# A change to a kernel

A Trainium2 kernel in Tile for eight cores. Each change is traced through the code before it is run; then its result is given, and at the end why.

## The inputs

From the reference program:

~~~python
kernel_name = 'mk_seq_preln_d1_jaxref_r8_2bed22'
~~~

The reference program's inputs, by name, type and shape, before any split over the cores:

~~~text
L0_attn_x: bfloat16 [2, 2048, 128]
L0_attn_in_proj_w: bfloat16 [128, 512]
L0_attn_conv_w: bfloat16 [256, 4]
L0_attn_conv_b: bfloat16 [256]
L0_attn_x_proj_w: bfloat16 [256, 40]
L0_attn_dt_proj_w: bfloat16 [8, 256]
L0_attn_dt_proj_b: bfloat16 [256]
L0_attn_A_log: bfloat16 [256, 16]
L0_attn_D: bfloat16 [256]
L0_attn_out_proj_w: bfloat16 [256, 128]
L0_attn_ln_g: bfloat16 [128]
L0_attn_ln_b: bfloat16 [128]
L0_ffn_centroids: bfloat16 [8, 128]
L0_ffn_gamma: bfloat16 [8, 128]
L0_ffn_beta: bfloat16 [8, 128]
L0_ffn_W1: bfloat16 [8, 512, 128]
L0_ffn_b1: bfloat16 [8, 512]
L0_ffn_W2: bfloat16 [8, 128, 512]
L0_ffn_b2: bfloat16 [8, 128]
~~~

## The kernel

This version passes the check below.

~~~python
from concourse import mybir
import concourse.bass as bass
F32 = mybir.dt.float32
BF = mybir.dt.bfloat16
U32 = mybir.dt.uint32
AF = mybir.ActivationFunctionType
OP = mybir.AluOpType
RG = [list(range(8))]
NCH = 4
TC = 512
TL = 64
PAD = 32
EPS = 1e-5
NEG = -1e30
def input_shard_spec():
    return {
        "L0_attn_dt_proj_w": (None, "core_b"),
        "L0_attn_dt_proj_b": ("core_b",),
        "L0_attn_A_log": ("core_b", "hbm"),
        "L0_attn_D": ("core_b",),
    }
def kernel(tc, ins, outs):
    nc = tc.nc
    V, S, G, PE, SY = nc.vector, nc.scalar, nc.gpsimd, nc.tensor, nc.sync
    I = {k[3:]: v[tuple(slice(None) for _ in v.shape)] for k, v in ins.items()}
    out = outs[0][:, :, :]
    from contextlib import ExitStack
    with ExitStack() as st:
        P = st.enter_context(tc.sbuf_pool(name="const", bufs=1))
        W = st.enter_context(tc.sbuf_pool(name="work", bufs=2))
        DR = st.enter_context(tc.tile_pool(name="dr", bufs=1, space=bass.MemoryType.DRAM))
        PJ = st.enter_context(tc.psum_pool(name="pj", bufs=2))
        YP = st.enter_context(tc.psum_pool(name="yp", bufs=1))
        TR = st.enter_context(tc.psum_pool(name="tr", bufs=1))
        HP = st.enter_context(tc.psum_pool(name="hp", bufs=3))
        MO = st.enter_context(tc.psum_pool(name="mo", bufs=1))
        pid = SY.partition_id()
        pida = S.partition_id()
        xt = P.tile([128, NCH, 128], BF, name="xt")
        xv = I["attn_x"].rearrange("b (c r t) d -> b r t c d", c=NCH, r=8)
        for b in range(2):
            SY.dma_start(out=xt[b * 64:(b + 1) * 64, :, :], in_=xv[b, bass.ds(pid, 1)].squeeze(0))
        bb = (pid >> 1) & 1
        bo = 1 - bb
        ab = (pida >> 1) & 1
        ao = 1 - ab
        ah = pida & 1
        wuz = P.tile([128, 3, 128], BF, name="wuz")
        ipw = I["attn_in_proj_w"].rearrange("c (z b d) -> c z b d", z=2, b=2)
        SY.dma_start(out=wuz[:, 0:2, :].unsqueeze(2), in_=ipw[:, :, bass.ds(bb, 1), :])
        SY.dma_start(out=wuz[:, 2:3, :], in_=ipw[:, 0, bass.ds(bo, 1), :])
        cwb = P.tile([128, 2, 512], BF, name="cwb")
        cwv = I["attn_conv_w"].rearrange("(b d) k -> b (d k)", b=2)
        SY.dma_start(out=cwb[:, 0, :], in_=cwv[bass.ds(bb, 1), :].broadcast_to((128, 512)))
        SY.dma_start(out=cwb[:, 1, :], in_=cwv[bass.ds(bo, 1), :].broadcast_to((128, 512)))
        rows = P.tile([32, 128], BF, name="rows")
        V.memset(rows[:], 0.0)
        cbv = I["attn_conv_b"].rearrange("(b d) -> b d", b=2)
        S.dma_start(out=rows[2:3, :], in_=cbv[bass.ds(ab, 1), :])
        S.dma_start(out=rows[3:4, :], in_=cbv[bass.ds(ao, 1), :])
        S.dma_start(out=rows[0:1, :], in_=I["attn_ln_g"].unsqueeze(0))
        S.dma_start(out=rows[1:2, :], in_=I["attn_ln_b"].unsqueeze(0))
        wx = P.tile([128, 2, 40], BF, name="wx")
        xpw = I["attn_x_proj_w"].rearrange("(b d) c -> b d c", b=2)
        S.dma_start(out=wx[:, 0:1, :], in_=xpw[bass.ds(ab, 1)].rearrange("b d c -> d b c"))
        S.dma_start(out=wx[:, 1:2, :], in_=xpw[bass.ds(ao, 1)].rearrange("b d c -> d b c"))
        SY.dma_start(out=rows[4:5, :], in_=I["attn_dt_proj_b"].unsqueeze(0))
        SY.dma_start(out=rows[5:6, :], in_=I["attn_D"].unsqueeze(0))
        SY.dma_start(out=rows[6:14, :], in_=I["ffn_gamma"][:, :])
        SY.dma_start(out=rows[14:22, :], in_=I["ffn_beta"][:, :])
        SY.dma_start(out=rows[22:30, :], in_=I["ffn_centroids"][:, :])
        alog = P.tile([128, 8], BF, name="alog")
        SY.dma_start(out=alog[:], in_=I["attn_A_log"][:, :])
        dtw = P.tile([16, 128], BF, name="dtw")
        SY.dma_start(out=dtw[0:8, :], in_=I["attn_dt_proj_w"][:, :])
        SY.dma_start(out=dtw[8:16, :], in_=I["attn_dt_proj_w"][:, :])
        wo = P.tile([128, 2, 128], BF, name="wo")
        SY.dma_start(out=wo[:], in_=I["attn_out_proj_w"].rearrange("(b d) m -> d b m", b=2))
        mb = P.tile([8, 8, 512], BF, name="mb")
        V.memset(mb[:], NEG)
        b2 = P.tile([8, 128], BF, name="b2")
        SY.dma_start(out=b2[:], in_=I["ffn_b2"][:, :])
        for e in range(8):
            SY.dma_start(out=mb[e:e + 1, e, :], in_=I["ffn_b1"][e:e + 1, :])
        w1r = P.tile([128, 32, 128], BF, name="w1r")
        SY.dma_start(out=w1r[:], in_=I["ffn_W1"].rearrange("e (k f) d -> f (e k) d", k=4))
        w2r = P.tile([128, 8, 512], BF, name="w2r")
        SY.dma_start(out=w2r[:], in_=I["ffn_W2"].rearrange("e d f -> d e f"))
        idf = P.tile([128, 128], F32, name="idf")
        idb = P.tile([128, 128], BF, name="idb")
        G.memset(idf[:], 1.0)
        G.affine_select(out=idf[:], in_=idf[:], compare_op=OP.is_equal, fill=0.0, base=0,
                        pattern=[[-1, 128]], channel_multiplier=1)
        V.tensor_copy(idb[:], idf[:])
        nh = P.tile([128, 8], F32, name="nh")
        G.memset(nh[:], -0.5)
        iot = P.tile([128, 8], F32, name="iot")
        iou = P.tile([128, 8], mybir.dt.int32, name="iou")
        G.iota(iou[:], pattern=[[1, 8]], base=0, channel_multiplier=0)
        V.tensor_copy(iot[:], iou[:])
        msk = P.tile([16, 1], F32, name="msk")
        G.memset(msk[:], -1.0)
        G.affine_select(out=msk[:], in_=msk[:], compare_op=OP.is_ge, fill=0.0, base=-8,
                        pattern=[[0, 1]], channel_multiplier=1)
        st6 = P.tile([128, NCH, 6], F32, name="st6")
        mv = P.tile([128, NCH, 2], F32, name="mv")
        for c in range(NCH):
            V.bn_stats(st6[:, c, :], xt[:, c, :])
        for c in range(NCH):
            V.bn_aggr(mv[:, c, :], st6[:, c, :])
        rs = P.tile([128, 2, NCH], F32, name="rs")
        V.tensor_scalar(rs[:, 0, :], mv[:, :, 1], 1.0 + EPS, EPS * EPS, OP.mult, OP.add)
        V.tensor_scalar(rs[:, 1, :], mv[:, :, 1], EPS, None, OP.add)
        rr = P.tile([128, 2, NCH], F32, name="rr")
        G.tensor_tensor(rr[:].rearrange("p a c -> p (a c)"), rs[:].rearrange("p a c -> p (a c)"), nh[:], OP.pow)
        xh = P.tile([128, NCH, 128], F32, name="xh")
        for c in range(NCH):
            V.tensor_scalar(xh[:, c, :], xt[:, c, :], mv[:, c, 0:1], rr[:, 0, c:c + 1], OP.subtract, OP.mult)
        pc = P.tile([128, 32], F32, name="pc")
        pps = TR.tile([128, 32], BF, name="pps", tag="tr")
        PE.transpose(pps[:], rows[:], idb[0:32, 0:32])
        V.tensor_copy(pc[:], pps[:])
        LNG, LNB, CB, DTB, DD = pc[:, 0:1], pc[:, 1:2], pc[:, 2:4], pc[:, 4:5], pc[:, 5:6]
        GAM, BET, CEN = pc[:, 6:14], pc[:, 14:22], pc[:, 22:30]
        wk = P.tile([128, 2, 4, 128], BF, name="wk")
        for s, src in ((0, 0), (1, 2)):
            V.tensor_tensor(wk[:, s, :, :], wuz[:, src, :].unsqueeze(1).broadcast_to((128, 4, 128)),
                            cwb[:, s, :].rearrange("p (d k) -> p k d", k=4), OP.mult)
        wxx = P.tile([128, 2, 32], BF, name="wxx")
        V.tensor_copy(wxx[:, :, 0:8], wx[:, :, 0:8])
        V.tensor_copy(wxx[:, :, 8:16], wx[:, :, 0:8])
        pidv = V.partition_id()
        vh = pidv & 1
        V.tensor_copy(wxx[:, :, 16:32].rearrange("p b (s n) -> p b s n", s=2),
                      wx[:, :, 8:40].rearrange("p b (s h n) -> p b s h n", s=2, h=2)[:, :, :, bass.ds(vh, 1), :].squeeze(3))
        am = P.tile([128, 8], F32, name="am")
        S.activation(am[:], alog[:], AF.Exp)
        V.tensor_scalar(am[:], am[:], -1.0, None, OP.mult)
        ddg = P.tile([128, 128], BF, name="ddg")
        dh = P.tile([128, 1], F32, name="dh")
        V.tensor_scalar(dh[:], DD, 0.5, None, OP.mult)
        V.tensor_scalar(ddg[:], idb[:], dh[:], None, OP.mult)
        xb = P.tile([128, PAD + NCH * TC], BF, name="xb")
        V.memset(xb[:, 0:PAD], 0.0)
        xs = P.tile([128, NCH, 2, 4, TL], BF, name="xs")
        with tc.collective(replica_groups=RG, shared_outs=[xb[:, PAD:]], sems=NCH) as cc:
            for c in range(NCH):
                tp = TR.tile([128, 128], F32, name="tp", tag="tr")
                PE.transpose(tp[:], xh[:, c, :], idf[:])
                V.tensor_scalar(xs[:, c], tp[:].rearrange("p (a t) -> p a t", a=2).unsqueeze(2).broadcast_to((128, 2, 4, TL)),
                                LNG, LNB, OP.mult, OP.add)
            for c in range(NCH):
                dst = xb[:, PAD + c * TC:PAD + (c + 1) * TC].rearrange("p (r t) -> p r t", r=8)
                inc = cc.remote_dma_broadcast_einops(dst, xs[:, c].rearrange("p a x t -> p (a x) t"), remote_sem=cc.sems[c],
                                                     rearrange="R p S f -> S p R f")
                cc.wait_inc(cc.sems[c], inc, acquire=[xb[:, PAD + c * TC:PAD + (c + 1) * TC]])
        xv1 = P.tile([128, NCH, 128], F32, name="xv1")
        for c in range(NCH):
            V.tensor_scalar(xv1[:, c, :], xt[:, c, :], mv[:, c, 0:1], rr[:, 1, c:c + 1], OP.subtract, OP.mult)
            G.tensor_tensor(xv1[:, c, :], xv1[:, c, :], xt[:, c, :], OP.add)
        uo = P.tile([128, NCH, TC], BF, name="uo")
        ux = P.tile([128, NCH, TC], BF, name="ux")
        zs = P.tile([128, NCH, TC], F32, name="zs")
        for c in range(NCH):
            for s, dst in ((0, uo), (1, ux)):
                ps = PJ.tile([128, TC], F32, name="ps", tag="pj")
                for k in range(4):
                    o = PAD + c * TC - 3 + k
                    PE.matmul(ps[:], wk[:, s, k, :], xb[:, o:o + TC], start=(k == 0), stop=(k == 3))
                S.activation(dst[:, c, :], ps[:], AF.Silu, bias=CB[:, s:s + 1])
        for c in range(NCH):
            ps = PJ.tile([128, TC], F32, name="ps", tag="pj")
            PE.matmul(ps[:], wuz[:, 1, :], xb[:, PAD + c * TC:PAD + (c + 1) * TC], start=True, stop=True)
            S.activation(zs[:, c, :], ps[:], AF.Silu)
        dbc = P.tile([32, NCH, TC], BF, name="dbc")
        dtk = P.tile([16, NCH, TC], BF, name="dtk")
        bc = []
        de = P.tile([128, NCH, TC], F32, name="de")
        du = P.tile([128, NCH, TC], BF, name="du")
        for c in range(NCH):
            ps = PJ.tile([32, TC], F32, name="psx", tag="pj")
            PE.matmul(ps[:], wxx[:, 0, :], uo[:, c, :], start=True, stop=False)
            PE.matmul(ps[:], wxx[:, 1, :], ux[:, c, :], start=False, stop=True)
            V.tensor_copy(dbc[:, c, :], ps[:])
            V.scalar_tensor_tensor(dtk[:, c, :], dbc[0:16, c, :], msk[:], ps[0:16, :], OP.mult, OP.add)
            bc.append(W.tile([128, 16, TC], BF, name="bc"))
            scr = DR.tile([16, TC], BF, name=f"scr{c}")
            SY.dma_start(out=scr[:], in_=dbc[16:32, c, :])
            for s in range(2):
                SY.dma_start(out=bc[c][:, s * 8:s * 8 + 8, :], in_=scr[s * 8:s * 8 + 8, :].unsqueeze(0).broadcast_to((128, 8, TC)))
            ps2 = PJ.tile([128, TC], F32, name="psd", tag="pj")
            PE.matmul(ps2[:], dtw[:], dtk[:, c, :], start=True, stop=True)
            S.activation(de[:, c, :], ps2[:], AF.Softplus, bias=DTB)
            V.tensor_tensor(du[:, c, :], de[:, c, :], uo[:, c, :], OP.mult)
        w1t = P.tile([128, 8, 512], BF, name="w1t")
        w2t = P.tile([128, 32, 128], BF, name="w2t")
        for e in range(8):
            t1 = TR.tile([128, 512], BF, name="t1", tag="tr")
            for k in range(4):
                PE.transpose(t1[:, k * 128:(k + 1) * 128], w1r[:, e * 4 + k, :], idb[:])
            nc.any.tensor_copy(w1t[:, e, :], t1[:])
            t2 = TR.tile([128, 512], BF, name="t2", tag="tr")
            for k in range(4):
                PE.transpose(t2[:, k * 128:(k + 1) * 128], w2r[:, e, k * 128:(k + 1) * 128], idb[:])
            nc.any.tensor_copy(w2t[:, e * 4:e * 4 + 4, :].rearrange("p k d -> p (k d)"), t2[:])
        ys = P.tile([128, NCH, 8, TL], BF, name="ys")
        yr = P.tile([128, NCH, 8, TL], BF, name="yr")
        fs_ = P.tile([128, NCH, 128], BF, name="fs_")
        fin = P.tile([128, NCH, 8, 128], BF, name="fin")
        ov = out.rearrange("b (c r t) d -> c b t r d", c=NCH, r=8)
        with tc.collective(replica_groups=RG, shared_outs=[yr[:], fin[:]], sems=2 * NCH) as cc:
            hprev = None
            for c in range(NCH):
                yp = YP.tile([128, TC], F32, name="yp")
                PE.matmul(yp[:], ddg[:], uo[:, c, :], start=True, stop=False)
                hcur = []
                for n in range(8):
                    da = W.tile([128, TC], F32, name="da", bufs=6)
                    db = W.tile([128, TC], BF, name="db", bufs=6)
                    h = W.tile([128, TC], BF, name="h", bufs=12)
                    q = W.tile([128, TC], BF, name="q", bufs=4)
                    S.activation(da[:], de[:, c, :], AF.Exp, scale=am[:, n:n + 1])
                    V.tensor_tensor(db[:], du[:, c, :], bc[c][:, n, :], OP.mult)
                    init = 0.0 if c == 0 else hprev[n][:, TC - 1:TC]
                    V.tensor_tensor_scan(h[:], da[:], db[:], init, OP.mult, OP.add)
                    G.tensor_tensor(q[:], h[:], bc[c][:, 8 + n, :], OP.mult)
                    PE.matmul(yp[:], idb[:], q[:], start=False, stop=(n == 7))
                    hcur.append(h)
                hprev = hcur
                V.tensor_tensor(ys[:, c].rearrange("p s t -> p (s t)"), yp[:], zs[:, c, :], OP.mult)
                inc = cc.remote_dma_broadcast_einops(yr[:, c], ys[:, c], remote_sem=cc.sems[c], rearrange="R p S f -> S p R f")
                cc.wait_inc(cc.sems[c], inc, acquire=[yr[:, c]])
                po = MO.tile([128, 128], F32, name="po", tag="mo")
                for a in range(2):
                    for k in range(4):
                        PE.matmul(po[a * 64:(a + 1) * 64, :], yr[:, c, 4 * a + k, :], wo[:, k // 2, :], start=(k == 0), stop=(k == 3))
                x1 = W.tile([128, 128], F32, name="x1")
                V.tensor_tensor(x1[:], po[:], xv1[:, c, :], OP.add)
                s6 = W.tile([128, 6], F32, name="s6")
                m2 = W.tile([128, 2], F32, name="m2")
                V.bn_stats(s6[:], x1[:])
                V.bn_aggr(m2[:], s6[:])
                r2 = W.tile([128, 2], F32, name="r2")
                V.tensor_scalar(r2[:, 0:1], m2[:, 1:2], 1.0 + EPS, EPS * EPS, OP.mult, OP.add)
                V.tensor_scalar(r2[:, 1:2], m2[:, 1:2], EPS, None, OP.add)
                r3 = W.tile([128, 2], F32, name="r3")
                G.tensor_tensor(r3[:], r2[:], nh[:, 0:2], OP.pow)
                f = W.tile([128, 128], F32, name="f")
                V.tensor_scalar(f[:], x1[:], m2[:, 0:1], r3[:, 1:2], OP.subtract, OP.mult)
                fb = W.tile([128, 128], BF, name="fb")
                V.tensor_scalar(fb[:], x1[:], m2[:, 0:1], r3[:, 0:1], OP.subtract, OP.mult)
                V.tensor_tensor(x1[:], x1[:], f[:], OP.add)
                tp = TR.tile([128, 128], F32, name="tpf", tag="tr")
                PE.transpose(tp[:], f[:], idf[:])
                fT = W.tile([128, 128], F32, name="fT")
                V.tensor_copy(fT[:], tp[:])
                sc = TR.tile([128, 8], F32, name="sc", tag="tr")
                PE.matmul(sc[:], fT[:], CEN, start=True, stop=True)
                scs = W.tile([128, 8], F32, name="scs")
                V.tensor_copy(scs[:], sc[:])
                mx = W.tile([128, 8], F32, name="mx")
                V.max(mx[:], scs[:])
                ix = W.tile([128, 8], U32, name="ix")
                V.max_index(ix[:], mx[:], scs[:])
                ixf = W.tile([128, 1], F32, name="ixf")
                V.tensor_copy(ixf[:], ix[:, 0:1])
                oh = W.tile([128, 8], BF, name="oh")
                V.tensor_scalar(oh[:], iot[:], ixf[:], None, OP.is_equal)
                al = W.tile([128, 1], F32, name="al")
                S.activation(al[:], mx[:, 0:1], AF.Exp, scale=-1.0)
                V.tensor_scalar(al[:], al[:], 1.0, None, OP.add)
                V.reciprocal(al[:], al[:])
                ohp = TR.tile([8, 128], BF, name="ohp", tag="tr")
                PE.transpose(ohp[:], oh[:], idb[:])
                ohT = W.tile([8, 128], BF, name="ohT")
                V.tensor_copy(ohT[:], ohp[:])
                fbp = TR.tile([128, 128], BF, name="fbp", tag="tr")
                PE.transpose(fbp[:], fb[:], idb[:])
                fbT = W.tile([128, 128], BF, name="fbT")
                V.tensor_copy(fbT[:], fbp[:])
                hd = W.tile([128, 32, 128], BF, name="hd")
                mo = MO.tile([128, 128], F32, name="mop", tag="mo")
                PE.matmul(mo[:], ohT[:], b2[:], start=True, stop=False)
                for e in range(8):
                    he = W.tile([128, 128], BF, name="he")
                    V.tensor_scalar(he[:], fbT[:], GAM[:, e:e + 1], BET[:, e:e + 1], OP.mult, OP.add)
                    hp = HP.tile([128, 4, 128], F32, name="hp")
                    for k in range(4):
                        PE.matmul(hp[:, k, :], w1t[:, e, k * 128:(k + 1) * 128], he[:], start=True, stop=False)
                        PE.matmul(hp[:, k, :], mb[:, e, k * 128:(k + 1) * 128], ohT[:], start=False, stop=True)
                    S.activation(hd[:, e * 4:e * 4 + 4, :], hp[:], AF.Relu)
                for j in range(32):
                    PE.matmul(mo[:], hd[:, j, :], w2t[:, j, :], start=False, stop=(j == 31))
                V.scalar_tensor_tensor(fs_[:, c, :], mo[:], al[:], x1[:], OP.mult, OP.add)
                inc = cc.remote_dma_broadcast_einops(fin[:, c], fs_[:, c], remote_sem=cc.sems[NCH + c], repeat="R p f -> S p R f")
                cc.wait_inc(cc.sems[NCH + c], inc, acquire=[fin[:, c]])
                for b in range(2):
                    SY.dma_start(out=ov[c, b], in_=fin[b * 64:(b + 1) * 64, c])
~~~

## The check

Each version is built for the chip and then run in the instruction-level simulator with its race detector on. The run must end, and the outputs must be finite and agree with the reference within bounds. A version can fail by a data race, a semaphore race, a deadlock, NaN or inf, wrong values, a read of memory that it has not written, or a refusal by the build. The simulator fills memory that was never written with NaN and refuses most reads of bytes that still belong to an earlier tile. Tile gives a tile its slot at its first write; tiles of one tag take their slots in the order in which the code first writes them, while other ready work may be reordered; a deadlock over slots is found when the kernel is built.

## Change 1, to the kernel above

~~~diff
--- before.py
+++ after.py
@@ -12,6 +12,7 @@
 PAD = 32
 EPS = 1e-5
 NEG = -1e30
+LOOK = 4
 def input_shard_spec():
     return {
         "L0_attn_dt_proj_w": (None, "core_b"),
@@ -29,22 +30,51 @@
         P = st.enter_context(tc.sbuf_pool(name="const", bufs=1))
         W = st.enter_context(tc.sbuf_pool(name="work", bufs=2))
         DR = st.enter_context(tc.tile_pool(name="dr", bufs=1, space=bass.MemoryType.DRAM))
-        PJ = st.enter_context(tc.psum_pool(name="pj", bufs=2))
+        PJ = st.enter_context(tc.psum_pool(name="pj", bufs=3))
         YP = st.enter_context(tc.psum_pool(name="yp", bufs=1))
         TR = st.enter_context(tc.psum_pool(name="tr", bufs=1))
-        HP = st.enter_context(tc.psum_pool(name="hp", bufs=3))
+        HP = st.enter_context(tc.psum_pool(name="hp", bufs=2))
         MO = st.enter_context(tc.psum_pool(name="mo", bufs=1))
+        xb = P.tile([128, PAD + NCH * TC], BF, name="xb")
+        wt = P.tile([128, 8, 1024], BF, name="wt")
+        ys = P.tile([128, NCH, 8, TL], BF, name="ys")
+        yr = P.tile([128, NCH, 8, TL], BF, name="yr")
+        fs_ = P.tile([128, NCH, 128], BF, name="fs_")
+        fin = P.tile([128, NCH, 8, 128], BF, name="fin")
+        st.enter_context(tc.manual_schedule())
+        cc = st.enter_context(tc.collective(replica_groups=RG, shared_outs=[xb[:, PAD:], wt[:], yr[:], fin[:]], sems=3 * NCH + 1))
+        SX, SW, SYR, SF = cc.sems[0:NCH], cc.sems[NCH], cc.sems[NCH + 1:2 * NCH + 1], cc.sems[2 * NCH + 1:3 * NCH + 1]
+        idf = P.tile([128, 128], F32, name="idf")
+        G.memset(idf[:], 1.0)
+        G.affine_select(out=idf[:], in_=idf[:], compare_op=OP.is_equal, fill=0.0, base=0,
+                        pattern=[[-1, 128]], channel_multiplier=1)
+        nh = P.tile([128, 8], F32, name="nh")
+        G.memset(nh[:], -0.5)
+        iot = P.tile([128, 8], F32, name="iot")
+        iou = P.tile([128, 8], mybir.dt.int32, name="iou")
+        G.iota(iou[:], pattern=[[1, 8]], base=0, channel_multiplier=0)
+        msk = P.tile([16, 1], F32, name="msk")
+        G.memset(msk[:], -1.0)
+        G.affine_select(out=msk[:], in_=msk[:], compare_op=OP.is_ge, fill=0.0, base=-8,
+                        pattern=[[0, 1]], channel_multiplier=1)
         pid = SY.partition_id()
         pida = S.partition_id()
         xt = P.tile([128, NCH, 128], BF, name="xt")
         xv = I["attn_x"].rearrange("b (c r t) d -> b r t c d", c=NCH, r=8)
-        for b in range(2):
-            SY.dma_start(out=xt[b * 64:(b + 1) * 64, :, :], in_=xv[b, bass.ds(pid, 1)].squeeze(0))
+        SY.dma_start(out=xt[0:64, :, :], in_=xv[0, bass.ds(pid, 1)].squeeze(0))
+        S.dma_start(out=xt[64:128, :, :], in_=xv[1, bass.ds(pida, 1)].squeeze(0))
         bb = (pid >> 1) & 1
         bo = 1 - bb
         ab = (pida >> 1) & 1
         ao = 1 - ab
-        ah = pida & 1
+        rowa = P.tile([4, 128], BF, name="rowa")
+        rows = P.tile([32, 128], BF, name="rows")
+        V.memset(rows[:], 0.0)
+        cbv = I["attn_conv_b"].rearrange("(b d) -> b d", b=2)
+        S.dma_start(out=rowa[0:1, :], in_=I["attn_ln_g"].unsqueeze(0))
+        S.dma_start(out=rowa[1:2, :], in_=I["attn_ln_b"].unsqueeze(0))
+        S.dma_start(out=rowa[2:3, :], in_=cbv[bass.ds(ab, 1), :])
+        S.dma_start(out=rowa[3:4, :], in_=cbv[bass.ds(ao, 1), :])
         wuz = P.tile([128, 3, 128], BF, name="wuz")
         ipw = I["attn_in_proj_w"].rearrange("c (z b d) -> c z b d", z=2, b=2)
         SY.dma_start(out=wuz[:, 0:2, :].unsqueeze(2), in_=ipw[:, :, bass.ds(bb, 1), :])
@@ -53,55 +83,40 @@
         cwv = I["attn_conv_w"].rearrange("(b d) k -> b (d k)", b=2)
         SY.dma_start(out=cwb[:, 0, :], in_=cwv[bass.ds(bb, 1), :].broadcast_to((128, 512)))
         SY.dma_start(out=cwb[:, 1, :], in_=cwv[bass.ds(bo, 1), :].broadcast_to((128, 512)))
-        rows = P.tile([32, 128], BF, name="rows")
-        V.memset(rows[:], 0.0)
-        cbv = I["attn_conv_b"].rearrange("(b d) -> b d", b=2)
-        S.dma_start(out=rows[2:3, :], in_=cbv[bass.ds(ab, 1), :])
-        S.dma_start(out=rows[3:4, :], in_=cbv[bass.ds(ao, 1), :])
-        S.dma_start(out=rows[0:1, :], in_=I["attn_ln_g"].unsqueeze(0))
-        S.dma_start(out=rows[1:2, :], in_=I["attn_ln_b"].unsqueeze(0))
         wx = P.tile([128, 2, 40], BF, name="wx")
         xpw = I["attn_x_proj_w"].rearrange("(b d) c -> b d c", b=2)
-        S.dma_start(out=wx[:, 0:1, :], in_=xpw[bass.ds(ab, 1)].rearrange("b d c -> d b c"))
-        S.dma_start(out=wx[:, 1:2, :], in_=xpw[bass.ds(ao, 1)].rearrange("b d c -> d b c"))
+        SY.dma_start(out=wx[:, 0:1, :], in_=xpw[bass.ds(bb, 1)].rearrange("b d c -> d b c"))
+        SY.dma_start(out=wx[:, 1:2, :], in_=xpw[bass.ds(bo, 1)].rearrange("b d c -> d b c"))
+        alog = P.tile([128, 8], BF, name="alog")
+        S.dma_start(out=alog[:], in_=I["attn_A_log"][:, :])
         SY.dma_start(out=rows[4:5, :], in_=I["attn_dt_proj_b"].unsqueeze(0))
         SY.dma_start(out=rows[5:6, :], in_=I["attn_D"].unsqueeze(0))
+        dtw = P.tile([16, 128], BF, name="dtw")
+        SY.dma_start(out=dtw[0:8, :], in_=I["attn_dt_proj_w"][:, :])
+        SY.dma_start(out=dtw[8:16, :], in_=I["attn_dt_proj_w"][:, :])
         SY.dma_start(out=rows[6:14, :], in_=I["ffn_gamma"][:, :])
         SY.dma_start(out=rows[14:22, :], in_=I["ffn_beta"][:, :])
         SY.dma_start(out=rows[22:30, :], in_=I["ffn_centroids"][:, :])
-        alog = P.tile([128, 8], BF, name="alog")
-        SY.dma_start(out=alog[:], in_=I["attn_A_log"][:, :])
-        dtw = P.tile([16, 128], BF, name="dtw")
-        SY.dma_start(out=dtw[0:8, :], in_=I["attn_dt_proj_w"][:, :])
-        SY.dma_start(out=dtw[8:16, :], in_=I["attn_dt_proj_w"][:, :])
+        w1r = P.tile([128, 4, 128], BF, name="w1r")
+        SY.dma_start(out=w1r[:], in_=I["ffn_W1"][bass.ds(pid, 1)].squeeze(0).rearrange("(k f) d -> f k d", k=4))
+        w2r = P.tile([128, 512], BF, name="w2r")
+        SY.dma_start(out=w2r[:], in_=I["ffn_W2"][bass.ds(pid, 1)].squeeze(0))
         wo = P.tile([128, 2, 128], BF, name="wo")
         SY.dma_start(out=wo[:], in_=I["attn_out_proj_w"].rearrange("(b d) m -> d b m", b=2))
-        mb = P.tile([8, 8, 512], BF, name="mb")
-        V.memset(mb[:], NEG)
-        b2 = P.tile([8, 128], BF, name="b2")
-        SY.dma_start(out=b2[:], in_=I["ffn_b2"][:, :])
-        for e in range(8):
-            SY.dma_start(out=mb[e:e + 1, e, :], in_=I["ffn_b1"][e:e + 1, :])
-        w1r = P.tile([128, 32, 128], BF, name="w1r")
-        SY.dma_start(out=w1r[:], in_=I["ffn_W1"].rearrange("e (k f) d -> f (e k) d", k=4))
-        w2r = P.tile([128, 8, 512], BF, name="w2r")
-        SY.dma_start(out=w2r[:], in_=I["ffn_W2"].rearrange("e d f -> d e f"))
-        idf = P.tile([128, 128], F32, name="idf")
+        b2 = P.tile([128, 128], BF, name="b2")
+        V.memset(b2[:], 0.0)
+        SY.dma_start(out=b2[0:8, :], in_=I["ffn_b2"][:, :])
+        b1t = P.tile([8, 512], BF, name="b1t")
+        SY.dma_start(out=b1t[:], in_=I["ffn_b1"][:, :])
         idb = P.tile([128, 128], BF, name="idb")
-        G.memset(idf[:], 1.0)
-        G.affine_select(out=idf[:], in_=idf[:], compare_op=OP.is_equal, fill=0.0, base=0,
-                        pattern=[[-1, 128]], channel_multiplier=1)
+        wrm = P.tile([128, 512], BF, name="wrm")
+        V.memset(wrm[:], 0.0)
         V.tensor_copy(idb[:], idf[:])
-        nh = P.tile([128, 8], F32, name="nh")
-        G.memset(nh[:], -0.5)
-        iot = P.tile([128, 8], F32, name="iot")
-        iou = P.tile([128, 8], mybir.dt.int32, name="iou")
-        G.iota(iou[:], pattern=[[1, 8]], base=0, channel_multiplier=0)
-        V.tensor_copy(iot[:], iou[:])
-        msk = P.tile([16, 1], F32, name="msk")
-        G.memset(msk[:], -1.0)
-        G.affine_select(out=msk[:], in_=msk[:], compare_op=OP.is_ge, fill=0.0, base=-8,
-                        pattern=[[0, 1]], channel_multiplier=1)
+        def warm(k):
+            for _ in range(k):
+                w = PJ.tile([128, 512], F32, name="wps", tag="pj")
+                PE.matmul(w[:], wrm[:, 0:128], wrm[:], start=True, stop=True)
+        warm(8)
         st6 = P.tile([128, NCH, 6], F32, name="st6")
         mv = P.tile([128, NCH, 2], F32, name="mv")
         for c in range(NCH):
@@ -111,17 +126,34 @@
         rs = P.tile([128, 2, NCH], F32, name="rs")
         V.tensor_scalar(rs[:, 0, :], mv[:, :, 1], 1.0 + EPS, EPS * EPS, OP.mult, OP.add)
         V.tensor_scalar(rs[:, 1, :], mv[:, :, 1], EPS, None, OP.add)
+        rq = P.tile([128, 2, NCH], F32, name="rq")
+        S.activation(rq[:], rs[:], AF.Sqrt)
         rr = P.tile([128, 2, NCH], F32, name="rr")
-        G.tensor_tensor(rr[:].rearrange("p a c -> p (a c)"), rs[:].rearrange("p a c -> p (a c)"), nh[:], OP.pow)
+        V.reciprocal(rr[:], rq[:])
         xh = P.tile([128, NCH, 128], F32, name="xh")
+        pa = P.tile([128, 4], F32, name="pa")
+        pps0 = TR.tile([128, 4], BF, name="pps0", tag="tr")
+        PE.transpose(pps0[:], rowa[:], idb[0:4, 0:4])
+        V.tensor_copy(pa[:], pps0[:])
+        LNG, LNB, CB = pa[:, 0:1], pa[:, 1:2], pa[:, 2:4]
+        xs = P.tile([128, NCH, 2, 4, TL], BF, name="xs")
         for c in range(NCH):
             V.tensor_scalar(xh[:, c, :], xt[:, c, :], mv[:, c, 0:1], rr[:, 0, c:c + 1], OP.subtract, OP.mult)
-        pc = P.tile([128, 32], F32, name="pc")
-        pps = TR.tile([128, 32], BF, name="pps", tag="tr")
-        PE.transpose(pps[:], rows[:], idb[0:32, 0:32])
-        V.tensor_copy(pc[:], pps[:])
-        LNG, LNB, CB, DTB, DD = pc[:, 0:1], pc[:, 1:2], pc[:, 2:4], pc[:, 4:5], pc[:, 5:6]
-        GAM, BET, CEN = pc[:, 6:14], pc[:, 14:22], pc[:, 22:30]
+        for c in range(NCH):
+            tp = PJ.tile([128, 128], F32, name="tp", tag="pj")
+            PE.transpose(tp[:], xh[:, c, :], idf[:])
+            src = tp[:].rearrange("p (a t) -> p a t", a=2).unsqueeze(2).broadcast_to((128, 2, 4, TL))
+            if c % 2 == 0:
+                V.tensor_scalar(xs[:, c], src, LNG, LNB, OP.mult, OP.add)
+            else:
+                S.activation(xs[:, c], src, AF.Identity, scale=LNG, bias=LNB)
+            dst = xb[:, PAD + c * TC:PAD + (c + 1) * TC].rearrange("p (r t) -> p r t", r=8)
+            inc = cc.remote_dma_broadcast_einops(dst, xs[:, c].rearrange("p a x t -> p (a x) t"), remote_sem=SX[c],
+                                                 rearrange="R p S f -> S p R f")
+            cc.wait_inc(SX[c], inc, acquire=[xb[:, PAD + c * TC:PAD + (c + 1) * TC]])
+        V.memset(xb[:, 0:PAD], 0.0)
+        am = P.tile([128, 8], F32, name="am")
+        S.activation(am[:], alog[:], AF.Exp)
         wk = P.tile([128, 2, 4, 128], BF, name="wk")
         for s, src in ((0, 0), (1, 2)):
             V.tensor_tensor(wk[:, s, :, :], wuz[:, src, :].unsqueeze(1).broadcast_to((128, 4, 128)),
@@ -133,166 +165,266 @@
         vh = pidv & 1
         V.tensor_copy(wxx[:, :, 16:32].rearrange("p b (s n) -> p b s n", s=2),
                       wx[:, :, 8:40].rearrange("p b (s h n) -> p b s h n", s=2, h=2)[:, :, :, bass.ds(vh, 1), :].squeeze(3))
-        am = P.tile([128, 8], F32, name="am")
-        S.activation(am[:], alog[:], AF.Exp)
         V.tensor_scalar(am[:], am[:], -1.0, None, OP.mult)
+        pc = P.tile([128, 32], F32, name="pc")
+        pps = TR.tile([128, 32], BF, name="pps", tag="tr")
+        PE.transpose(pps[:], rows[:], idb[0:32, 0:32])
+        V.tensor_copy(pc[:], pps[:])
+        DTB, DD = pc[:, 4:5], pc[:, 5:6]
+        GAM, BET, CEN = pc[:, 6:14], pc[:, 14:22], pc[:, 22:30]
         ddg = P.tile([128, 128], BF, name="ddg")
         dh = P.tile([128, 1], F32, name="dh")
         V.tensor_scalar(dh[:], DD, 0.5, None, OP.mult)
         V.tensor_scalar(ddg[:], idb[:], dh[:], None, OP.mult)
-        xb = P.tile([128, PAD + NCH * TC], BF, name="xb")
-        V.memset(xb[:, 0:PAD], 0.0)
-        xs = P.tile([128, NCH, 2, 4, TL], BF, name="xs")
-        with tc.collective(replica_groups=RG, shared_outs=[xb[:, PAD:]], sems=NCH) as cc:
-            for c in range(NCH):
-                tp = TR.tile([128, 128], F32, name="tp", tag="tr")
-                PE.transpose(tp[:], xh[:, c, :], idf[:])
-                V.tensor_scalar(xs[:, c], tp[:].rearrange("p (a t) -> p a t", a=2).unsqueeze(2).broadcast_to((128, 2, 4, TL)),
-                                LNG, LNB, OP.mult, OP.add)
-            for c in range(NCH):
-                dst = xb[:, PAD + c * TC:PAD + (c + 1) * TC].rearrange("p (r t) -> p r t", r=8)
-                inc = cc.remote_dma_broadcast_einops(dst, xs[:, c].rearrange("p a x t -> p (a x) t"), remote_sem=cc.sems[c],
-                                                     rearrange="R p S f -> S p R f")
-                cc.wait_inc(cc.sems[c], inc, acquire=[xb[:, PAD + c * TC:PAD + (c + 1) * TC]])
-        xv1 = P.tile([128, NCH, 128], F32, name="xv1")
-        for c in range(NCH):
-            V.tensor_scalar(xv1[:, c, :], xt[:, c, :], mv[:, c, 0:1], rr[:, 1, c:c + 1], OP.subtract, OP.mult)
-            G.tensor_tensor(xv1[:, c, :], xv1[:, c, :], xt[:, c, :], OP.add)
+        sel = P.tile([32, 8, 128], BF, name="sel")
+        V.tensor_copy(sel[:], idb[0:32, 16:24].unsqueeze(2).broadcast_to((32, 8, 128)))
+        V.tensor_copy(iot[:], iou[:])
+        nid = P.tile([8, 8], F32, name="nid")
+        V.tensor_scalar(nid[:], idf[0:8, 0:8], 1.0, -NEG, OP.subtract, OP.mult)
+        mb = P.tile([128, 8, 512], BF, name="mb")
+        G.memset(mb[:], 0.0)
+        ohT = [P.tile([128, 128], BF, name=f"ohT{k}") for k in range(2)]
+        for t in ohT:
+            G.memset(t[:], 0.0)
+        for e in range(8):
+            G.tensor_scalar(mb[0:8, e, :], b1t[:], idf[0:8, e:e + 1], nid[:, e:e + 1], OP.mult, OP.add)
         uo = P.tile([128, NCH, TC], BF, name="uo")
         ux = P.tile([128, NCH, TC], BF, name="ux")
         zs = P.tile([128, NCH, TC], F32, name="zs")
-        for c in range(NCH):
-            for s, dst in ((0, uo), (1, ux)):
-                ps = PJ.tile([128, TC], F32, name="ps", tag="pj")
-                for k in range(4):
-                    o = PAD + c * TC - 3 + k
-                    PE.matmul(ps[:], wk[:, s, k, :], xb[:, o:o + TC], start=(k == 0), stop=(k == 3))
-                S.activation(dst[:, c, :], ps[:], AF.Silu, bias=CB[:, s:s + 1])
-        for c in range(NCH):
+        dbc = P.tile([32, NCH, TC], BF, name="dbc")
+        dtk = P.tile([16, NCH, TC], BF, name="dtk")
+        de = P.tile([128, NCH, TC], F32, name="de")
+        du = P.tile([128, NCH, TC], BF, name="du")
+        xv1 = P.tile([128, NCH, 128], F32, name="xv1")
+        def conv(c, s):
+            dst = (uo, ux)[s]
+            ps = PJ.tile([128, TC], F32, name="ps", tag="pj")
+            for k in range(4):
+                o = PAD + c * TC - 3 + k
+                PE.matmul(ps[:], wk[:, s, k, :], xb[:, o:o + TC], start=(k == 0), stop=(k == 3))
+            S.activation(dst[:, c, :], ps[:], AF.Silu, bias=CB[:, s:s + 1])
+        def zproj(c):
             ps = PJ.tile([128, TC], F32, name="ps", tag="pj")
             PE.matmul(ps[:], wuz[:, 1, :], xb[:, PAD + c * TC:PAD + (c + 1) * TC], start=True, stop=True)
             S.activation(zs[:, c, :], ps[:], AF.Silu)
-        dbc = P.tile([32, NCH, TC], BF, name="dbc")
-        dtk = P.tile([16, NCH, TC], BF, name="dtk")
-        bc = []
-        de = P.tile([128, NCH, TC], F32, name="de")
-        du = P.tile([128, NCH, TC], BF, name="du")
-        for c in range(NCH):
+        dps = {}
+        def xproj(c):
             ps = PJ.tile([32, TC], F32, name="psx", tag="pj")
             PE.matmul(ps[:], wxx[:, 0, :], uo[:, c, :], start=True, stop=False)
             PE.matmul(ps[:], wxx[:, 1, :], ux[:, c, :], start=False, stop=True)
-            V.tensor_copy(dbc[:, c, :], ps[:])
+            if c == 0:
+                V.tensor_copy(dbc[:, c, :], ps[:])
+            else:
+                S.activation(dbc[:, c, :], ps[:], AF.Copy)
             V.scalar_tensor_tensor(dtk[:, c, :], dbc[0:16, c, :], msk[:], ps[0:16, :], OP.mult, OP.add)
-            bc.append(W.tile([128, 16, TC], BF, name="bc"))
-            scr = DR.tile([16, TC], BF, name=f"scr{c}")
-            SY.dma_start(out=scr[:], in_=dbc[16:32, c, :])
-            for s in range(2):
-                SY.dma_start(out=bc[c][:, s * 8:s * 8 + 8, :], in_=scr[s * 8:s * 8 + 8, :].unsqueeze(0).broadcast_to((128, 8, TC)))
             ps2 = PJ.tile([128, TC], F32, name="psd", tag="pj")
             PE.matmul(ps2[:], dtw[:], dtk[:, c, :], start=True, stop=True)
-            S.activation(de[:, c, :], ps2[:], AF.Softplus, bias=DTB)
-            V.tensor_tensor(du[:, c, :], de[:, c, :], uo[:, c, :], OP.mult)
-        w1t = P.tile([128, 8, 512], BF, name="w1t")
-        w2t = P.tile([128, 32, 128], BF, name="w2t")
-        for e in range(8):
-            t1 = TR.tile([128, 512], BF, name="t1", tag="tr")
-            for k in range(4):
-                PE.transpose(t1[:, k * 128:(k + 1) * 128], w1r[:, e * 4 + k, :], idb[:])
-            nc.any.tensor_copy(w1t[:, e, :], t1[:])
-            t2 = TR.tile([128, 512], BF, name="t2", tag="tr")
-            for k in range(4):
-                PE.transpose(t2[:, k * 128:(k + 1) * 128], w2r[:, e, k * 128:(k + 1) * 128], idb[:])
-            nc.any.tensor_copy(w2t[:, e * 4:e * 4 + 4, :].rearrange("p k d -> p (k d)"), t2[:])
-        ys = P.tile([128, NCH, 8, TL], BF, name="ys")
-        yr = P.tile([128, NCH, 8, TL], BF, name="yr")
-        fs_ = P.tile([128, NCH, 128], BF, name="fs_")
-        fin = P.tile([128, NCH, 8, 128], BF, name="fin")
+            dps[c] = ps2
+        def softplus(c):
+            S.activation(de[:, c, :], dps[c][:], AF.Softplus, bias=DTB)
+            (V if c == 0 else G).tensor_tensor(du[:, c, :], de[:, c, :], uo[:, c, :], OP.mult)
+        bc = {}
+        scr = {}
+        def bstore(c):
+            scr[c] = DR.tile([16, TC], BF, name=f"scr{c}")
+            SY.dma_start(out=scr[c][:], in_=dbc[16:32, c, :])
+        def bload(c):
+            bc[c] = W.tile([128, 16, TC], BF, name="bc")
+            for s in ((8, 12), (4, 8), (12, 16)) if c == 0 else ((0, 4), (8, 12), (4, 8), (12, 16)):
+                SY.dma_start(out=bc[c][:, s[0]:s[1], :],
+                             in_=scr[c][s[0]:s[1], :].unsqueeze(0).broadcast_to((128, s[1] - s[0], TC)))
+        das, hh, yps = {}, {}, {}
+        def expo(c, n):
+            da = W.tile([128, TC], F32, name="da", bufs=8)
+            S.activation(da[:], de[:, c, :], AF.Exp, scale=am[:, n:n + 1])
+            das[c, n] = da
+        def scan(c, n):
+            if n == 0:
+                yps[c] = YP.tile([128, TC], F32, name="yp")
+                PE.matmul(yps[c][:], ddg[:], uo[:, c, :], start=True, stop=False)
+            db = W.tile([128, TC], BF, name="db", bufs=4)
+            h = W.tile([128, TC], BF, name="h", bufs=12)
+            q = W.tile([128, TC], BF, name="q", bufs=4)
+            if c == 0 and n < 4:
+                bp = HP.tile([128, TC], F32, name="bp", tag="hp")
+                PE.matmul(bp[:], sel[:, n, :], dbc[:, 0, :], start=True, stop=True)
+                V.tensor_tensor(db[:], du[:, c, :], bp[:], OP.mult)
+            else:
+                V.tensor_tensor(db[:], du[:, c, :], bc[c][:, n, :], OP.mult)
+            init = 0.0 if c == 0 else hh[c - 1, n][:, TC - 1:TC]
+            V.tensor_tensor_scan(h[:], das[c, n][:], db[:], init, OP.mult, OP.add)
+            hh[c, n] = h
+            G.tensor_tensor(q[:], h[:], bc[c][:, 8 + n, :], OP.mult)
+            return q
+        def acc(c, n, q):
+            PE.matmul(yps[c][:], idb[:], q[:], start=False, stop=(n == 7))
+        def yout(c):
+            V.tensor_tensor(ys[:, c].rearrange("p s t -> p (s t)"), yps[c][:], zs[:, c, :], OP.mult)
+            inc = cc.remote_dma_broadcast_einops(yr[:, c], ys[:, c], remote_sem=SYR[c], rearrange="R p S f -> S p R f")
+            cc.wait_inc(SYR[c], inc, acquire=[yr[:, c]])
+        m = {}
+        def m1(c):
+            po = TR.tile([128, 128], F32, name="po", tag="tr")
+            for a in range(2):
+                for k in range(4):
+                    PE.matmul(po[a * 64:(a + 1) * 64, :], yr[:, c, 4 * a + k, :], wo[:, k // 2, :], start=(k == 0), stop=(k == 3))
+            x1 = W.tile([128, 128], F32, name="x1")
+            V.tensor_tensor(x1[:], po[:], xv1[:, c, :], OP.add)
+            s6 = W.tile([128, 6], F32, name="s6")
+            m2 = W.tile([128, 2], F32, name="m2")
+            V.bn_stats(s6[:], x1[:])
+            V.bn_aggr(m2[:], s6[:])
+            r2 = W.tile([128, 2], F32, name="r2")
+            V.tensor_scalar(r2[:, 0:1], m2[:, 1:2], 1.0 + EPS, EPS * EPS, OP.mult, OP.add)
+            V.tensor_scalar(r2[:, 1:2], m2[:, 1:2], EPS, None, OP.add)
+            r3 = W.tile([128, 2], F32, name="r3")
+            G.tensor_tensor(r3[:], r2[:], nh[:, 0:2], OP.pow)
+            m[c] = dict(x1=x1, m2=m2, r3=r3)
+        def m2f(c):
+            d = m[c]
+            x1, m2, r3 = d["x1"], d["m2"], d["r3"]
+            f = W.tile([128, 128], F32, name="f")
+            V.tensor_scalar(f[:], x1[:], m2[:, 0:1], r3[:, 1:2], OP.subtract, OP.mult)
+            fb = W.tile([128, 128], BF, name="fb")
+            V.tensor_scalar(fb[:], x1[:], m2[:, 0:1], r3[:, 0:1], OP.subtract, OP.mult)
+            V.tensor_tensor(x1[:], x1[:], f[:], OP.add)
+            tp = TR.tile([128, 128], F32, name="tpf", tag="tr")
+            PE.transpose(tp[:], f[:], idf[:])
+            fT = W.tile([128, 128], F32, name="fT")
+            S.activation(fT[:], tp[:], AF.Copy)
+            fbp = TR.tile([128, 128], BF, name="fbp", tag="tr")
+            PE.transpose(fbp[:], fb[:], idb[:])
+            d["fbT"] = W.tile([128, 128], BF, name="fbT")
+            S.activation(d["fbT"][:], fbp[:], AF.Copy)
+            d["sc"] = TR.tile([128, 8], F32, name="sc", tag="tr")
+            PE.matmul(d["sc"][:], fT[:], CEN, start=True, stop=True)
+        def m3(c):
+            d = m[c]
+            scs = W.tile([128, 8], F32, name="scs")
+            V.tensor_copy(scs[:], d["sc"][:])
+            mx = W.tile([128, 8], F32, name="mx")
+            V.max(mx[:], scs[:])
+            ix = W.tile([128, 8], U32, name="ix")
+            V.max_index(ix[:], mx[:], scs[:])
+            ixf = W.tile([128, 1], F32, name="ixf")
+            V.tensor_copy(ixf[:], ix[:, 0:1])
+            oh = W.tile([128, 8], BF, name="oh")
+            V.tensor_scalar(oh[:], iot[:], ixf[:], None, OP.is_equal)
+            al = W.tile([128, 1], F32, name="al")
+            S.activation(al[:], mx[:, 0:1], AF.Exp, scale=-1.0)
+            ohp = TR.tile([8, 128], BF, name="ohp", tag="tr")
+            PE.transpose(ohp[:], oh[:], idb[:])
+            S.activation(ohT[c % 2][0:8, :], ohp[:], AF.Copy)
+            d["al"] = al
+        def m4(c):
+            d = m[c]
+            V.tensor_scalar(d["al"][:], d["al"][:], 1.0, None, OP.add)
+            V.reciprocal(d["al"][:], d["al"][:])
+            d["he"] = W.tile([128, 8, 128], BF, name="he")
+            for e in range(8):
+                V.tensor_scalar(d["he"][:, e, :], d["fbT"][:], GAM[:, e:e + 1], BET[:, e:e + 1], OP.mult, OP.add)
+            d["hd"] = W.tile([128, 32, 128], BF, name="hd")
+        def m5(c, e):
+            d = m[c]
+            if e < 8:
+                hp = HP.tile([128, 4, 128], F32, name="hp", tag="hp")
+                for k in range(4):
+                    PE.matmul(hp[:, k, :], wt[:, e, k * 128:(k + 1) * 128], d["he"][:, e, :], start=True, stop=False)
+                    PE.matmul(hp[:, k, :], mb[:, e, k * 128:(k + 1) * 128], ohT[c % 2][:], start=False, stop=True)
+                S.activation(d["hd"][:, e * 4:e * 4 + 4, :], hp[:], AF.Relu)
+            if e == 0:
+                d["mo"] = MO.tile([128, 128], F32, name="mop")
+                PE.matmul(d["mo"][:], ohT[c % 2][:], b2[:], start=True, stop=False)
+            else:
+                for j in range(4 * (e - 1), 4 * e):
+                    PE.matmul(d["mo"][:], d["hd"][:, j, :], wt[:, e - 1, 512 + (j % 4) * 128:512 + (j % 4 + 1) * 128],
+                              start=False, stop=(j == 31))
         ov = out.rearrange("b (c r t) d -> c b t r d", c=NCH, r=8)
-        with tc.collective(replica_groups=RG, shared_outs=[yr[:], fin[:]], sems=2 * NCH) as cc:
-            hprev = None
-            for c in range(NCH):
-                yp = YP.tile([128, TC], F32, name="yp")
-                PE.matmul(yp[:], ddg[:], uo[:, c, :], start=True, stop=False)
-                hcur = []
-                for n in range(8):
-                    da = W.tile([128, TC], F32, name="da", bufs=6)
-                    db = W.tile([128, TC], BF, name="db", bufs=6)
-                    h = W.tile([128, TC], BF, name="h", bufs=12)
-                    q = W.tile([128, TC], BF, name="q", bufs=4)
-                    S.activation(da[:], de[:, c, :], AF.Exp, scale=am[:, n:n + 1])
-                    V.tensor_tensor(db[:], du[:, c, :], bc[c][:, n, :], OP.mult)
-                    init = 0.0 if c == 0 else hprev[n][:, TC - 1:TC]
-                    V.tensor_tensor_scan(h[:], da[:], db[:], init, OP.mult, OP.add)
-                    G.tensor_tensor(q[:], h[:], bc[c][:, 8 + n, :], OP.mult)
-                    PE.matmul(yp[:], idb[:], q[:], start=False, stop=(n == 7))
-                    hcur.append(h)
-                hprev = hcur
-                V.tensor_tensor(ys[:, c].rearrange("p s t -> p (s t)"), yp[:], zs[:, c, :], OP.mult)
-                inc = cc.remote_dma_broadcast_einops(yr[:, c], ys[:, c], remote_sem=cc.sems[c], rearrange="R p S f -> S p R f")
-                cc.wait_inc(cc.sems[c], inc, acquire=[yr[:, c]])
-                po = MO.tile([128, 128], F32, name="po", tag="mo")
-                for a in range(2):
-                    for k in range(4):
-                        PE.matmul(po[a * 64:(a + 1) * 64, :], yr[:, c, 4 * a + k, :], wo[:, k // 2, :], start=(k == 0), stop=(k == 3))
-                x1 = W.tile([128, 128], F32, name="x1")
-                V.tensor_tensor(x1[:], po[:], xv1[:, c, :], OP.add)
-                s6 = W.tile([128, 6], F32, name="s6")
-                m2 = W.tile([128, 2], F32, name="m2")
-                V.bn_stats(s6[:], x1[:])
-                V.bn_aggr(m2[:], s6[:])
-                r2 = W.tile([128, 2], F32, name="r2")
-                V.tensor_scalar(r2[:, 0:1], m2[:, 1:2], 1.0 + EPS, EPS * EPS, OP.mult, OP.add)
-                V.tensor_scalar(r2[:, 1:2], m2[:, 1:2], EPS, None, OP.add)
-                r3 = W.tile([128, 2], F32, name="r3")
-                G.tensor_tensor(r3[:], r2[:], nh[:, 0:2], OP.pow)
-                f = W.tile([128, 128], F32, name="f")
-                V.tensor_scalar(f[:], x1[:], m2[:, 0:1], r3[:, 1:2], OP.subtract, OP.mult)
-                fb = W.tile([128, 128], BF, name="fb")
-                V.tensor_scalar(fb[:], x1[:], m2[:, 0:1], r3[:, 0:1], OP.subtract, OP.mult)
-                V.tensor_tensor(x1[:], x1[:], f[:], OP.add)
-                tp = TR.tile([128, 128], F32, name="tpf", tag="tr")
-                PE.transpose(tp[:], f[:], idf[:])
-                fT = W.tile([128, 128], F32, name="fT")
-                V.tensor_copy(fT[:], tp[:])
-                sc = TR.tile([128, 8], F32, name="sc", tag="tr")
-                PE.matmul(sc[:], fT[:], CEN, start=True, stop=True)
-                scs = W.tile([128, 8], F32, name="scs")
-                V.tensor_copy(scs[:], sc[:])
-                mx = W.tile([128, 8], F32, name="mx")
-                V.max(mx[:], scs[:])
-                ix = W.tile([128, 8], U32, name="ix")
-                V.max_index(ix[:], mx[:], scs[:])
-                ixf = W.tile([128, 1], F32, name="ixf")
-                V.tensor_copy(ixf[:], ix[:, 0:1])
-                oh = W.tile([128, 8], BF, name="oh")
-                V.tensor_scalar(oh[:], iot[:], ixf[:], None, OP.is_equal)
-                al = W.tile([128, 1], F32, name="al")
-                S.activation(al[:], mx[:, 0:1], AF.Exp, scale=-1.0)
-                V.tensor_scalar(al[:], al[:], 1.0, None, OP.add)
-                V.reciprocal(al[:], al[:])
-                ohp = TR.tile([8, 128], BF, name="ohp", tag="tr")
-                PE.transpose(ohp[:], oh[:], idb[:])
-                ohT = W.tile([8, 128], BF, name="ohT")
-                V.tensor_copy(ohT[:], ohp[:])
-                fbp = TR.tile([128, 128], BF, name="fbp", tag="tr")
-                PE.transpose(fbp[:], fb[:], idb[:])
-                fbT = W.tile([128, 128], BF, name="fbT")
-                V.tensor_copy(fbT[:], fbp[:])
-                hd = W.tile([128, 32, 128], BF, name="hd")
-                mo = MO.tile([128, 128], F32, name="mop", tag="mo")
-                PE.matmul(mo[:], ohT[:], b2[:], start=True, stop=False)
-                for e in range(8):
-                    he = W.tile([128, 128], BF, name="he")
-                    V.tensor_scalar(he[:], fbT[:], GAM[:, e:e + 1], BET[:, e:e + 1], OP.mult, OP.add)
-                    hp = HP.tile([128, 4, 128], F32, name="hp")
-                    for k in range(4):
-                        PE.matmul(hp[:, k, :], w1t[:, e, k * 128:(k + 1) * 128], he[:], start=True, stop=False)
-                        PE.matmul(hp[:, k, :], mb[:, e, k * 128:(k + 1) * 128], ohT[:], start=False, stop=True)
-                    S.activation(hd[:, e * 4:e * 4 + 4, :], hp[:], AF.Relu)
-                for j in range(32):
-                    PE.matmul(mo[:], hd[:, j, :], w2t[:, j, :], start=False, stop=(j == 31))
-                V.scalar_tensor_tensor(fs_[:, c, :], mo[:], al[:], x1[:], OP.mult, OP.add)
-                inc = cc.remote_dma_broadcast_einops(fin[:, c], fs_[:, c], remote_sem=cc.sems[NCH + c], repeat="R p f -> S p R f")
-                cc.wait_inc(cc.sems[NCH + c], inc, acquire=[fin[:, c]])
-                for b in range(2):
-                    SY.dma_start(out=ov[c, b], in_=fin[b * 64:(b + 1) * 64, c])
+        def m6(c):
+            d = m[c]
+            V.scalar_tensor_tensor(fs_[:, c, :], d["mo"][:], d["al"][:], d["x1"][:], OP.mult, OP.add)
+            inc = cc.remote_dma_broadcast_einops(fin[:, c], fs_[:, c], remote_sem=SF[c], repeat="R p f -> S p R f")
+            cc.wait_inc(SF[c], inc, acquire=[fin[:, c]])
+            for b in range(2):
+                (SY, S)[b if c == NCH - 1 else 0].dma_start(out=ov[c, b], in_=fin[b * 64:(b + 1) * 64, c])
+        def weights():
+            wn = P.tile([128, 1024], BF, name="wn")
+            for j, src in ((0, [w1r[:, k, :] for k in range(4)]), (1, [w2r[:, k * 128:(k + 1) * 128] for k in range(4)])):
+                t1 = TR.tile([128, 512], BF, name="t1", tag="tr")
+                for k in range(4):
+                    PE.transpose(t1[:, k * 128:(k + 1) * 128], src[k], idb[:])
+                S.activation(wn[:, j * 512:(j + 1) * 512], t1[:], AF.Copy)
+            inc = cc.remote_dma_broadcast_einops(wt[:], wn[:], remote_sem=SW, repeat="R p f -> S p R f")
+            cc.wait_inc(SW, inc, acquire=[wt[:]])
+        def xres(c):
+            V.tensor_scalar(xv1[:, c, :], xt[:, c, :], mv[:, c, 0:1], rr[:, 1, c:c + 1], OP.subtract, OP.mult)
+            G.tensor_tensor(xv1[:, c, :], xv1[:, c, :], xt[:, c, :], OP.add)
+        warm(4)
+        conv(0, 0)
+        conv(0, 1)
+        zproj(0)
+        xproj(0)
+        bstore(0)
+        bload(0)
+        conv(1, 0)
+        softplus(0)
+        for n in range(8):
+            expo(0, n)
+        weights()
+        pend = None
+        block = [lambda: conv(1, 1), lambda: zproj(1), lambda: (xproj(1), conv(2, 0)), lambda: (conv(2, 1), zproj(2)),
+                 lambda: (xproj(2), conv(3, 0)), lambda: (conv(3, 1), zproj(3)), lambda: xproj(3), lambda: None]
+        for c in range(NCH):
+            for n in range(8):
+                q = scan(c, n)
+                if c == 0:
+                    block[n]()
+                    if n < 4:
+                        xres(n)
+                    if n == 7:
+                        for k in range(1, NCH):
+                            softplus(k)
+                            bstore(k)
+                        bload(1)
+                        for k in range(LOOK):
+                            expo(1, k)
+                else:
+                    i = c * 8 + n + LOOK
+                    if i < NCH * 8:
+                        expo(i // 8, i % 8)
+                if c > 0:
+                    p = c - 1
+                    if n == 1:
+                        m1(p)
+                    elif n == 2:
+                        m2f(p)
+                    elif n == 3:
+                        m3(p)
+                    elif n == 4:
+                        m4(p)
+                        m5(p, 0)
+                    elif n >= 5:
+                        m5(p, n - 4)
+                if c > 1:
+                    p = c - 2
+                    if n < 4:
+                        m5(p, 4 + n)
+                    elif n == 4:
+                        m5(p, 8)
+                        m6(p)
+                acc(c, n, q)
+            yout(c)
+            if 1 <= c + 2 < NCH:
+                bload(c + 2)
+        p = NCH - 2
+        for e in range(4, 9):
+            m5(p, e)
+        m6(p)
+        p = NCH - 1
+        m1(p)
+        m2f(p)
+        m3(p)
+        m4(p)
+        for e in range(9):
+            m5(p, e)
+        m6(p)
~~~

### Trace

1. Hunks, in order.
 - `LOOK = 4` is added.
 - PSUM pools become pj 3, yp 1, tr 1, hp 2, mo 1, a total of 8 banks.
 - `xb`, `ys`, `yr`, `fs_`, `fin` move to the front, with a new tile `wt`. `tc.manual_schedule()` and one collective with 13 semaphores cover the rest of the body.
 - The gpsimd constants move up. `xt` loads on two queues, and `rowa` is split off `rows`.
 - W1/W2 are loaded for one expert per core. `b2`, `mb` and `ohT` grow to 128 partitions. `wrm` and `warm` are added.
 - The rsqrt becomes Sqrt plus reciprocal. The x exchange alternates the vector and scalar engines and uses tag `pj`.
 - `sel`, `nid` and a computed `mb` are added.
 - The body becomes functions `conv`, `zproj`, `xproj`, `softplus`, `bstore`, `bload`, `expo`, `scan`, `acc`, `yout`, `m1` to `m6`, `weights` and `xres`. An interleaved driver calls them.
 - `po` moves from tag `mo` to tag `tr`; `mop` is the only tile left in the pool of one bank.

2. Semaphores. `SX` is 0:4, `SW` is 4, `SYR` is 5:9, `SF` is 9:13. These are 4+1+4+4 = 13 and equal `3 * NCH + 1`. Each has one send and one wait. Each core sends part c before it waits for part c, so no cycle of cores arises from `SX`, `SW`, `SYR` or `SF`. The shared outputs `xb[:, PAD:]`, `wt`, `yr`, `fin` have no local writer; `V.memset(xb[:, 0:PAD], 0.0)` touches only the pad. Closed.

3. Expert mask. `nid` is (idf - 1) * 1e30: 0 on the diagonal and -1e30 off it. `mb[0:8, e, :]` is `b1t * idf[:, e] + nid[:, e]`, so row e holds b1[e] and the other seven rows hold -1e30. Rows 8 to 127 are zeroed by `G.memset(mb[:], 0.0)`. `ohT` is zeroed whole, then rows 0:8 are written; `b2` likewise. No unwritten byte is read and no NaN arises from 0 times a finite value. Closed.

4. `sel` and chunk 0. `idb[0:32, 16:24]` gives a one at partition 16+n, so `bp` is row 16+n of `dbc`, the B row. `bload(0)` skips rows 0:4, and `scan(0, n<4)` takes B from `bp`, while C rows 8:16 are loaded. For n = 4 to 7 rows 4:8 are loaded. The vector multiply has only `bp` in PSUM. Closed.

5. Weights. Each core transposes its own expert into `wn`: columns 0:512 for W1, 512:1024 for W2. The broadcast places sender e at `wt[:, e]`. `m5` reads `wt[:, e, k*128...]` and `wt[:, e-1, 512 + (j%4)*128...]` with j from 4(e-1) to 4e-1. The indices agree.

6. Tag `pj`, 3 slots. Do the held `psd` tiles lock it? `psd1` is held from `xproj(1)` and `psd2` from `xproj(2)`, until the softplus calls after n = 7. `conv(3, 0)`, `conv(3, 1)`, `zproj(3)` and `psx` of chunk 3 use the third slot in turn. `psd3` takes it after both readers of `psx` finish. With slots drawn from free ones, three suffice.

7. Work tags. `da` has 8: eight for chunk 0, then four after scan(0,7), then one per scan. `h` has 12: a tile lives until the scan eight later. `bc` has 2: `bload(2)` follows all scans of chunk 0, and `bload(3)` those of chunk 1. `x1`, `al`, `hd` overlap for two chunks with two slots; `he` has two slots as well. `ohT[c % 2]` is rewritten for chunk c-1 at n = 3, when c-3 is finished. `yp` is read by `yout(c)` before the next `scan(c+1, 0)`. These close.

8. Tag `tr`, 1 slot. `sc` is written at the end of `m2f` (n = 2) and read at the start of `m3` (n = 3). Between them come `acc`, `scan`, `expo` and, for c > 1, `m5`, which take no `tr` tile. `ohp` follows the read of `sc`. Closed.

9. Tag `mop`, 1 slot: `d["mo"] = MO.tile(...)` with its first write in `m5(p, 0)` and last reader in `m6(p)`. Walk the driver.
 - c = 1, n = 4: `m4(0)`, `m5(0, 0)`: mop of chunk 0 takes the only bank.
 - c = 1, n = 5, 6, 7: `m5(0, 1)`, `m5(0, 2)`, `m5(0, 3)`.
 - c = 2, n = 0 to 3: `m5(0, 4)` to `m5(0, 7)`. The last accumulates j = 24 to 27.
 - c = 2, n = 4: the block `if c > 0` runs first with p = 1: `m4(1)`, `m5(1, 0)`. After it comes `if c > 1` with p = 0: `m5(0, 8)`, `m6(0)`.

10. Is the bank free when `m5(1, 0)` writes `PE.matmul(d["mo"][:], ohT[c % 2][:], b2[:], start=True, stop=False)`? Chunk 0 still owes the matmuls j = 28 to 31 with `stop=(j == 31)` and the read in `V.scalar_tensor_tensor(fs_[:, c, :], d["mo"][:], ...)`. Both are written after that matmul. The new tile needs its slot at this first write, and the slot comes free only after `m6(0)`. `m6(0)` needs `m5(0, 8)`, which stands behind the waiting matmul on the tensor engine. That is a cycle.

11. Could another bank or a reordering break it? `MO` has `bufs=1`, and the other seven banks belong to other pools. Without `manual_schedule` ready matmuls of `m5(0, 8)` could be pulled ahead of the blocked first write. The body is under `tc.manual_schedule()`, whose code is not printed; its name and the hand interleaving indicate that written order is kept on each engine. The Trainium skill's page on TensorE says MATMULs start and complete in program order, so the hardware cannot pass the blocked one either.

12. Same place for c = 3: `m5(2, 0)` precedes `m5(1, 8)`, the same cycle. The tail has `m5(2, 4..8)`, `m6(2)` before `m5(3, 0)`, which would be clean.

13. Weighing. Exchange, masks, weight indices and the other tags close. The one fault is the single `mop` bank claimed by chunk 1 before chunk 0 finishes. In written order it is met on every run and would be found when the kernel is built. The remaining doubt is whether the manual schedule still lets ready work pass. The forecast is a deadlock over the slot of `mop`.

Verdict before the run: it deadlocks (chance of passing: 7 in 100).

### Result

The version deadlocked.

~~~text
concourse.bass_interp.DeadlockException: Deadlock detected!
Tile mop_912 (needed by I-913, InstMatmult from kernel.py::337) is waiting for a slot of tag 'mop' (without tag= or offset=, a tile's tag is its name) of pool 'mo' (bufs=1); all of that tag's slots are held by mop_658.
If the tiles on a line above must be live at the same time, raise bufs= for their tag or give some of them another tag.
Core 0, ins I-914, InstMatmult from kernel.py::340 deadlocked waiting for instruction I-913, InstMatmult from kernel.py::337 to start in instruction I-914
Core 0, ins I-915, InstMatmult from kernel.py::340 deadlocked waiting for instruction I-914, InstMatmult from kernel.py::340 to start in instruction I-915
Core 0, ins I-916, InstMatmult from kernel.py::340 deadlocked waiting for instruction I-915, InstMatmult from kernel.py::340 to start in instruction I-916
Core 0, ins I-918, InstTensorScalarPtr from kernel.py::345 deadlocked waiting for instruction I-917, InstMatmult from kernel.py::340 to complete in instruction I-918
Core 0, ins I-919, InstRemoteDMABroadcastHostgenTriggerAnt from kernel.py::346 deadlocked waiting for instruction I-918, InstTensorScalarPtr from kernel.py::345 to complete in instruction I-919
Core 0, ins I-920, InstRemoteWaitInc from kernel.py::347 deadlocked waiting for instruction I-919, InstRemoteDMABroadcastHostgenTriggerAnt from kernel.py::346 to complete in instruction I-920
Core 0, ins I-921, InstDMACopy from kernel.py::349 deadlocked waiting for instruction I-920, InstRemoteWaitInc from kernel.py::347 to complete in instruction I-921
Core 0, ins I-922, InstDMACopy from kernel.py::349 deadlocked waiting for instruction I-920, InstRemoteWaitInc from kernel.py::347 to complete in instruction I-922
Core 0, ins I-922, InstDMACopy from kernel.py::349
~~~

## Trying a fix

Steps 9 and 10 found this: `mop_912` is chunk 1's tile, first written by I-913 in `m5(1, 0)`, and `mop_658` is chunk 0's, awaiting `m5(0, 8)` (I-914 onward) and `m6(0)` (I-918). Step 12's repeat at c = 3 is cured by the same lines.

~~~diff
--- before.py
+++ after.py
@@ -402,4 +402,7 @@
                         m3(p)
                     elif n == 4:
+                        if c > 1:
+                            m5(c - 2, 8)
+                            m6(c - 2)
                         m4(p)
                         m5(p, 0)
@@ -410,7 +413,4 @@
                     if n < 4:
                         m5(p, 4 + n)
-                    elif n == 4:
-                        m5(p, 8)
-                        m6(p)
                 acc(c, n, q)
             yout(c)
~~~

At n = 4 the last matmuls and the read of chunk c-2 now precede the first `mop` write of chunk c-1, so one bank serves c = 2, c = 3 and the tail. No tile or byte is added, and every input of `m6(c - 2)` is written earlier. Numerical drift or a race in the exchanges, hidden until now because the run stopped early, is the remaining risk, and it is modest. Chance of passing: 85 in 100.

The patched version passed the check.

The run confirms that the patched lines pass the check at c = 2, c = 3 and in the tail; the patched version was not run on a chip. The patch cures the fault. It orders more than the slot requires: `m4(c - 1)` and expert 0's `hp` matmuls now stand behind `m6(c - 2)`, although only the first `mop` write needed to. No other place needs mending.

## Why change 1 failed

The rule is that a tile takes its slot at its first write, and a one-slot tag gives it only after the previous tile's last access, here the read in `m6`. Its first half comes from the statement of the check; the second is inferred from the message, which shows the slot still held by `mop_658`. Before the change each chunk's code ran from its first `mop` write through the read into `fs_` before the next chunk's code began, so no accumulator's first write was placed ahead of an older one's last reader.

On a chip. The build stops while the instructions are being ordered, so no program exists and nothing reaches a chip.

The trace in hindsight. The forecast was right. Step 10 decided it, on the walk in step 9. Step 11 inferred from the name of `manual_schedule` that written order is kept; the message bears this out where it matters, with I-914 waiting for I-913 "to start". The same ordering at c = 3 in step 12 is right by the printed code but was never reached in the failing run, and the patched version does not have it. The passing run bears out, for the simulator, the closures of steps 2 to 8, whose lines the patched version leaves alone apart from where `m5(c - 2, 8)` and `m6(c - 2)` stand.

To carry over. When a hand-ordered pipeline overlaps chunks and a tag has one slot, find for each trip the next chunk's first write and check that the previous chunk's last access is written before it, including inside a single trip where two stages meet.
